# A change to a kernel

A Trainium2 kernel in raw Bass. Each change is traced through the code before it is run; then its result is given, and at the end why.

## The inputs

From the reference program:

~~~python
kernel_name = 'mk_sandwich_d1_jaxref_r4_d1c13b'
_drawn_inputs = setup_inputs
def setup_inputs(seed: int=0):
    np.random.seed(seed)
    _w = jnp.asarray
    def _L0_attn_setup():
        import jax, jax.numpy as jnp
        import numpy as np
        EMBED_DIM = 512
        NUM_HEADS = 16
        HEAD_DIM = EMBED_DIM // NUM_HEADS
        WINDOW = 128
        THETA = 10000.0
        def _rope_cos_sin(seq_len, dim, dtype):
            inv_freq = 1.0 / THETA ** (jnp.arange(0, dim, 2, dtype=jnp.float32) / dim)
            t = jnp.arange(seq_len, dtype=jnp.float32)
            angles = t[:, None] * inv_freq[None, :]
            angles = jnp.repeat(angles, 2, axis=-1)
            return (jnp.cos(angles).astype(dtype), jnp.sin(angles).astype(dtype))
        def _rotate_half(x):
            x2 = x.reshape(*x.shape[:-1], x.shape[-1] // 2, 2)
            rot = jnp.stack([-x2[..., 1], x2[..., 0]], axis=-1)
            return rot.reshape(x.shape)
        key = jax.random.key(seed)
        k1, k2, k3, k4 = jax.random.split(key, 4)
        x = jax.random.normal(k1, (2, 512, EMBED_DIM), dtype=jnp.float32)
        scale = 1.0 / np.sqrt(EMBED_DIM)
        W_qkv = jax.random.normal(k2, (EMBED_DIM, 3 * EMBED_DIM), dtype=jnp.float32) * scale
        W_out = jax.random.normal(k3, (EMBED_DIM, EMBED_DIM), dtype=jnp.float32) * scale
        b_out = jax.random.normal(k4, (EMBED_DIM,), dtype=jnp.float32) * 0.01
        return {'x': x, 'W_qkv': W_qkv, 'W_out': W_out, 'b_out': b_out}
    _L0_attn_in = _L0_attn_setup()
    def _L0_ffn_setup():
        import jax, jax.numpy as jnp
        import numpy as np
        D_MODEL = 512
        D_EXPERT = 2048
        EPS = 1e-08
        def ternary_quant(w):
            scale = jnp.mean(jnp.abs(w)) + EPS
            q = jnp.clip(jnp.round(w / scale), -1.0, 1.0) * scale
            return w + jax.lax.stop_gradient(q - w)
        key = jax.random.key(seed)
        k_x, k_up, k_gate, k_down = jax.random.split(key, 4)
        std_in = 1.0 / np.sqrt(D_MODEL)
        std_exp = 1.0 / np.sqrt(D_EXPERT)
        return {'x': jax.random.normal(k_x, (4, 512, D_MODEL), dtype=jnp.float32), 'W_up': jax.random.normal(k_up, (D_EXPERT, D_MODEL), dtype=jnp.float32) * std_in, 'W_gate': jax.random.normal(k_gate, (D_EXPERT, D_MODEL), dtype=jnp.float32) * std_in, 'W_down': jax.random.normal(k_down, (D_MODEL, D_EXPERT), dtype=jnp.float32) * std_exp}
    _L0_ffn_in = _L0_ffn_setup()
    _d = {'L0_attn_x': _L0_attn_in['x'], 'L0_attn_W_qkv': _L0_attn_in['W_qkv'], 'L0_attn_W_out': _L0_attn_in['W_out'], 'L0_attn_b_out': _L0_attn_in['b_out'], 'L0_ffn_W_up': _L0_ffn_in['W_up'], 'L0_ffn_W_gate': _L0_ffn_in['W_gate'], 'L0_ffn_W_down': _L0_ffn_in['W_down']}
    _x0 = _d['L0_attn_x']
    _d['L0_attn_x'] = jax.random.normal(jax.random.fold_in(jax.random.key(seed), 1), (2, 2048, 512), dtype=_x0.dtype)
    del _x0
    return _d
def setup_inputs(seed=0):
    import zlib
    import numpy as np
    out = dict(_drawn_inputs(seed))
    spreads = {}
    factors = {}
    for name, (base, spread) in spreads.items():
        noise = np.random.default_rng([zlib.crc32(name.encode()), seed]).standard_normal(out[name].shape)
        drawn = base * np.exp(spread * noise) if base else spread * noise
        out[name] = jnp.asarray(drawn.astype(out[name].dtype))
    for name, factor in factors.items():
        out[name] = (out[name] * factor).astype(out[name].dtype)
    return out
~~~

## The kernel

This version passes the check below. Parts that the changes do not touch are left out, as marked.

~~~python
from contextlib import ExitStack
import numpy as np
import concourse.bass as bass
from concourse import mybir
P = 128
F32 = mybir.dt.float32
F16 = mybir.dt.float16
I32 = mybir.dt.int32
ALU = mybir.AluOpType
ACT = mybir.ActivationFunctionType
AX = mybir.AxisListType
D = 512
H = 16
HD = D // H
WINDOW = P
F = 2048
BATCH, SEQ = 2, 2048
TOK = BATCH * SEQ
MT = 512
NM = TOK // MT
TT = MT // P
# ... lines 22 to 27 stand in the diff
QKV_SCALE = 32.0
P_SCALE = 2.0 ** 14
XN_SCALE = 2.0 ** 10
H_SCALE = 2.0 ** -3
# ... lines 32 to 45 stand in the diff
    [("Y", 1, (1, 2))],
    [("Y", 1, (3,)), ("Q", 3, (0,))],
    [("Q", 3, (1, 2, 3))],
    [("K", 3, (0, 1))],
    [("K", 3, (2, 3))],
    [("V", 3, (0, 1, 2))],
    [("V", 3, (3,)), ("Y", 2, (0, 1))],
# ... lines 53 to 67 left out
BEFORE = ([("T", k) for k in range(DC)]
          + [("Q", 0), ("K", 0), ("V", 0), ("Q", 1), ("K", 1)])
AFTER = [("OT", 3)] + [("Y", t) for t in range(TT)]
# ... lines 71 to 75 left out
class Plan:
    def __init__(self, of_previous, of_next):
# ... lines 78 to 82 left out
        self.jobs = []
        self.ends = [[] for _ in self.steps]
        for step in self.steps:
            for kind, idx, _ in step:
                if (kind, idx) not in self.jobs:
                    self.jobs.append((kind, idx))
        for job in self.jobs:
# ... lines 90 to 102 stand in the diff
    if isinstance(value, int) and value <= 0:
        return
    engine.wait_ge(semaphore, value)
def worked_out(engine, *values):
    return [v if isinstance(v, int) else engine.snap(engine.to_reg(v)) for v in values]
def settled(engine, semaphore):
    engine.wait_ge(semaphore, 1)
def layer(nc, x, w_qkv, w_out, b_out, w_up, w_gate, w_down, cos_t, sin_t, bands, ident_in, out):
    with ExitStack() as whole:
        X = whole.enter_context(nc.sbuf_tensor("X", [P, NM * TT, D], F32))
        ident = whole.enter_context(nc.sbuf_tensor("ident", [P, P], F32))
        minus_half = whole.enter_context(nc.sbuf_tensor("minus_half", [P, TT], F32))
        weights = whole.enter_context(nc.sbuf_tensor("weights", [P, D * F // P], F32))
        w_up_in = whole.enter_context(nc.semaphore("w_up_in"))
        partial = whole.enter_context(nc.sbuf_tensor("partial", [P, 3, PARTS], F32))
# ... lines 118 to 120 left out
def attention(nc, X, ident, minus_half, weights, w_up_in, w_up, partial,
              x, w_qkv, w_out, b_out, cos_t, sin_t, bands, ident_in):
    with ExitStack() as ctx:
        def sb(name, shape, dt=F32):
            return ctx.enter_context(nc.sbuf_tensor(name, shape, dt))
        def ps(name):
            return ctx.enter_context(nc.psum_tensor(name, [P, 512], F32))
        def sem(name):
            return ctx.enter_context(nc.semaphore(name))
# ... lines 130 to 132 left out
        cosT = sb("cosT", [P, MT])
        sinT = sb("sinT", [P, MT])
        band = sb("band", [P, 2 * P])
        band0 = sb("band0", [P, 2 * P])
# ... lines 137 to 148 left out
        split = sb("split", [P, 2, 2, MT], F16)
        Qp = sb("Qp", [P, 2, 4, MT], F16)
        Kp = sb("Kp", [P, 2, 4, MT], F16)
        Kc = sb("Kc", [P, H, P], F16)
        Vp = sb("Vp", [P, 2, TT, 4, 2 * HD], F16)
# ... lines 154 to 164 stand in the diff
        wmax, wmax_all, p2, p2_inv, p2_sq = (sb(n, [P, 1]) for n in ("wmax", "wmax_all", "p2", "p2_inv", "p2_sq"))
        wmax_parts = sb("wmax_parts", [P, 3])
        p2_bits = sb("p2_bits", [P, 1], I32)
# ... lines 168 to 183 stand in the diff
        cos_done, swap_done, v_hi_done, v_lo_done = (
            sem("cos_done"), sem("swap_done"), sem("v_hi_done"), sem("v_lo_done"))
        xnT_done, oT_done, y_copied = sem("xnT_done"), sem("oT_done"), sem("y_copied")
        sin_done, rot_done, r_hi_done, r_lo_done = sem("sin_done"), sem("rot_done"), sem("r_hi_done"), sem("r_lo_done")
        k_carried, v_carried = sem("k_carried"), sem("v_carried")
        x_stats, x_mv, x_var, x_rstd, xn_done = sem("x_stats"), sem("x_mv"), sem("x_var"), sem("x_rstd"), sem("xn_done")
        y_stats, y_mv, y_var, y_rstd = sem("y_stats"), sem("y_mv"), sem("y_var"), sem("y_rstd")
        z_done, x1_done = sem("z_done"), sem("x1_done")
        def emptied(engine, job, i):
            kind, idx = job
            i = tile_of(job, i)
            if kind in ("Q", "K"):
                at_least(engine, swap_done, 2 * (i * NG + idx) + (1 if kind == "Q" else 2))
            elif kind == "V":
                at_least(engine, v_lo_done, i * NG + idx + 1)
            elif kind == "OT":
                at_least(engine, oT_done, i * NG + idx + 1)
            elif kind == "T":
                at_least(engine, xnT_done, i * DC + idx + 1)
            elif kind == "Y":
                at_least(engine, y_copied, i * TT + idx + 1)
        block = ctx.enter_context(nc.Block())
        @block.sync
        def _(sp):
            x_tiles = x.rearrange("b (n p) d -> p (b n) d", p=P)
            sp.dma_start(X[:, 0:TT, :], x_tiles[:, 0:TT, :]).then_inc(x0_in, 16)
            sp.dma_start(ident[:], ident_in).then_inc(const_in, 16)
            for part in range(3):
                sp.dma_start(W[:, part], w_qkv[part].rearrange("(c p) n -> p c n", p=P)).then_inc(w_in[part], 16)
            sp.dma_start(band[:], bands[1]).then_inc(const_in, 16)
            sp.dma_start(cosT[:], cos_t[0]).then_inc(table_in, 16)
            sp.dma_start(sinT[:], sin_t[0]).then_inc(table_in, 16)
            sp.dma_start(band0[:], bands[0]).then_inc(band0_in, 16)
            sp.dma_start(X[:, TT:2 * TT, :], x_tiles[:, TT:2 * TT, :]).then_inc(x1_in, 16)
# ... lines 218 to 265 stand in the diff
            macro_tile(NM - 1, LAST)
        @block.gpsimd
        def _(pool):
            pool.memset(minus_half[:], -0.5).then_inc(set_up, 1)
# ... lines 270 to 272 left out
            def rstd_of_x(i):
                moments = worked_out(pool, TT * (i + 1))[0]
                settled(pool, set_up)
                pool.wait_ge(x_mv, moments)
                pool.tensor_scalar(var_x[:], mv_x[:, :, 1], EPS, None, ALU.add).then_inc(x_var, 1)
                pool.wait_ge(x_var, i + 1)
                pool.tensor_tensor(rstd_x[:], var_x[:], minus_half[:], ALU.pow).then_inc(x_rstd, 1)
            def rstd_of_y(i, t):
                n = i * TT + t + 1
                moments = worked_out(pool, n)[0]
                settled(pool, set_up)
                pool.wait_ge(y_mv, moments)
                pool.tensor_scalar(var_y[:, t:t + 1], mv_y[:, t, 1:2], EPS, None, ALU.add).then_inc(y_var, 1)
                pool.wait_ge(y_var, n)
                pool.tensor_tensor(rstd_y[:, t:t + 1], var_y[:, t:t + 1], minus_half[:, t:t + 1],
                                   ALU.pow).then_inc(y_rstd, 1)
            def rotate(i, g):
                n = 2 * (i * NG + g)
                def times_sin(a):
                    pool.wait_ge(swap_done, n + a + 1)
                    pool.tensor_tensor(swp[:, a, :], swp[:, a, :], sinT[:], ALU.mult).then_inc(sin_done, 1)
                def add(a):
                    pool.wait_ge(cos_done, n + a + 1)
                    pool.wait_ge(sin_done, n + a + 1)
                    pool.tensor_tensor(rot[:, a, :], rot[:, a, :], swp[:, a, :], ALU.add).then_inc(rot_done, 1)
                def low(a):
                    pool.wait_ge(r_hi_done, n + a + 1)
                    pool.tensor_tensor(split[:, a, 1], rot[:, a, :], split[:, a, 0], ALU.subtract).then_inc(r_lo_done, 1)
                times_sin(0)
                add(0)
                times_sin(1)
                low(0)
                add(1)
                low(1)
            def residual(i, t):
                pool.wait_ge(z_done, TT * i + t + 1)
                row = X[:, bass.ds(i * TT + t, 1), :]
                pool.tensor_tensor(row, row, y_sb[:, t:t + 1, :], ALU.add).then_inc(x1_done, 1)
            def macro_tile(i, plan):
                for g in range(NG):
                    if plan is not LAST and g == 1:
                        rstd_of_x(i + 1)
                    if plan is not FIRST:
                        rstd_of_y(i - 1, g)
                    if g < 2:
                        rotate(i, g + 2)
                    elif plan is not LAST:
                        rotate(i + 1, g - 2)
                    if plan is not FIRST:
                        residual(i - 1, g)
            rstd_of_x(0)
            pool.wait_ge(wmax_done, 1)
            pool.partition_all_reduce(wmax_all[:], wmax[:], P, bass.bass_isa.ReduceOp.max).then_inc(wmax_spread, 1)
            rotate(0, 0)
            rotate(0, 1)
            macro_tile(0, FIRST)
            with pool.Fori(1, NM - 1) as i:
                macro_tile(i, MIDDLE)
            macro_tile(NM - 1, LAST)
# ... lines 332 to 336 left out
        def _(act):
            def empty(job, i, number, bank):
                kind, g = job
                n = tile_of(job, i) * NG + g
                if kind == "V":
                    act.wait_ge(job_full, number + 1)
                    at_least(act, av_done, (n - 1) * STEPS)
                    at_least(act, v_carried, n - 1)
                    nc.scalar.activation(Vp[:, g % 2, :, :, 0:HD],
                                         J_ps[bank][:].rearrange("p (t h d) -> p t h d", t=TT, h=4),
                                         ACT.Copy).then_inc(v_hi_done, 1)
                elif kind == "OT":
                    act.wait_ge(job_full, number + 1)
                    nc.scalar.activation(oT[:, g, :], J_ps[bank][:], ACT.Copy).then_inc(oT_done, 1)
                elif kind == "T":
                    act.wait_ge(job_full, number + 1)
                    nc.scalar.activation(xnT[:, g, :], J_ps[bank][:], ACT.Identity,
                                         scale=w_scale[:]).then_inc(xnT_done, 1)
            def rotated_high(job, i):
                kind, g = job
                a = "QK".index(kind)
                n = tile_of(job, i) * NG + g
                act.wait_ge(rot_done, 2 * n + a + 1)
                at_least(act, (q_spilled, k_spilled)[a], 16 * n)
                nc.scalar.activation(split[:, a, 0], rot[:, a, :], ACT.Copy).then_inc(r_hi_done, 1)
# ... lines 362 to 379 stand in the diff
                    if u + 1 < UNITS or plan is not LAST:
                        exp(i, u + 1)
                    for job in plan.ends[u]:
                        n = plan.jobs.index(job)
                        empty(job, i, jobs_before(plan, i) + n, bank_of(plan, n))
                    p_high(i, u)
                    if u >= 2:
                        rotations = [(job, i) for job in plan.ends[u - 2]]
                    else:
                        rotations = [(job, i - 1) for job in MIDDLE.ends[u - 2]] if plan is not FIRST else []
                    for job, of in rotations:
                        if job[0] in ("Q", "K"):
# ... lines 392 to 398 stand in the diff
            rotated_high(("Q", 1), -1)
            rotated_high(("K", 1), -1)
            exp(0, 0)
            macro_tile(0, FIRST)
            with act.Fori(1, NM - 1) as i:
# ... lines 404 to 411 stand in the diff
                at = k // 2 * part
                nc.scalar.activation(unused[k % 2][:, at:at + part], weights[:, k * part:(k + 1) * part], ACT.Abs,
                                     accum_out=partial[:, 0, k:k + 1])
        @block.vector
        def _(dve):
            def layer_norm_stats(i, t):
                x_row = X[:, bass.ds(i * TT + t, 1), :]
# ... lines 419 to 425 left out
            def layer_norm(i, t):
                dve.wait_ge(x_rstd, i + 1)
                x_row = X[:, bass.ds(i * TT + t, 1), :]
                nc.vector.tensor_scalar(xn[:, t:t + 1, :], x_row, mv_x[:, t, 0:1], rstd_x[:, t:t + 1],
                                        ALU.subtract, ALU.mult).then_inc(xn_done, 1)
            def empty(job, i, number, bank):
                kind, g = job
                tile = tile_of(job, i)
                n = tile * NG + g
                if kind in ("Q", "K"):
                    a = 0 if kind == "Q" else 1
                    dve.wait_ge(job_full, number + 1)
                    dve.wait_ge(table_in, 32 * (tile + 1))
                    at_least(dve, r_lo_done, 2 * n + a - 1)
                    nc.vector.tensor_tensor(rot[:, a, :], J_ps[bank][:], cosT[:], ALU.mult).then_inc(cos_done, 1)
                    nc.vector.stream_shuffle(swp[:, a, :], J_ps[bank][:],
                                             [d ^ 1 for d in range(HD)]).then_inc(swap_done, 1)
                elif kind == "V":
                    dve.wait_ge(v_hi_done, n + 1)
                    nc.vector.tensor_tensor(Vp[:, g % 2, :, :, HD:2 * HD],
                                            J_ps[bank][:].rearrange("p (t h d) -> p t h d", t=TT, h=4),
                                            Vp[:, g % 2, :, :, 0:HD], ALU.subtract).then_inc(v_lo_done, 1)
                elif kind == "Y":
                    dve.wait_ge(job_full, number + 1)
# ... lines 450 to 460 stand in the diff
                    e = nc.vector.tensor_tensor_reduce(
                        out=prob[:, u % 4, h, :], in0=S_ps[u % 2][:, h * 2 * P:(h + 1) * 2 * P],
                        in1=(band0 if first_tile else band)[:], scale=neg_score_scale[:], scalar=3.0e38,
                        op0=ALU.add, op1=ALU.min, accum_out=peak[:, u % 4, h:h + 1])
# ... lines 465 to 490 stand in the diff
                nc.vector.tensor_copy(Kc[:, 4 * g:4 * g + 4, :], Kp[:, g % 2, :, MT - P:MT]).then_inc(k_carried, 1)
            def carry_v(i, g):
                dve.wait_ge(av_done, (i * NG + g) * STEPS + 2)
                nc.vector.tensor_copy(Vc[:, 4 * g:4 * g + 4, :], Vp[:, g % 2, TT - 1, :, :]).then_inc(v_carried, 1)
# ... lines 495 to 502 left out
            def y_normalise(i, t):
                dve.wait_ge(y_rstd, i * TT + t + 1)
                nc.vector.tensor_scalar(y_sb[:, t, :], y_sb[:, t, :], mv_y[:, t, 0:1], rstd_y[:, t:t + 1],
                                        ALU.subtract, ALU.mult).then_inc(z_done, 1)
            def macro_tile(i, plan):
                for u in range(UNITS):
                    g, s = u // STEPS, u % STEPS
                    if u + 2 < UNITS or plan is not LAST:
                        logits(i, u + 2)
                    for job in plan.ends[u]:
# ... lines 513 to 522 stand in the diff
                        carry_v(i, g)
                    if plan is not LAST:
                        if 4 <= u < 4 + TT:
                            if u == 4:
                                dve.wait_ge(x1_in if plan is FIRST else x_rest_in, 16)
# ... lines 528 to 546 left out
            for part in range(3):
                dve.wait_ge(w_in[part], 16)
# ... lines 549 to 551 left out
            nc.vector.tensor_reduce(wmax[:], wmax_parts[:], AX.X, ALU.max).then_inc(wmax_done, 1)
# ... lines 553 to 558 left out
            nc.vector.reciprocal(p2_inv[:], p2[:]).then_inc(scales, 1)
            nc.vector.tensor_tensor(p2_sq[:], p2[:], p2[:], ALU.mult).then_inc(scales, 1)
            nc.vector.tensor_scalar(o_scale[:], p2[:], 1.0 / (QKV_SCALE * P_SCALE), None, ALU.mult).then_inc(scales, 1)
            dve.wait_ge(scales, 4)
            nc.vector.tensor_scalar(w_scale[:], p2_inv[:], QKV_SCALE, None, ALU.mult).then_inc(scales, 1)
            nc.vector.tensor_scalar(neg_score_scale[:], p2_sq[:], -float(np.float32(HD ** -0.5)) / QKV_SCALE ** 2,
                                    None, ALU.mult).then_inc(scales, 1)
            dve.wait_ge(scales, 7)
            dve.wait_ge(const_in, 32)
# ... lines 568 to 574 stand in the diff
            with dve.Fori(1, NM - 1) as i:
# ... lines 576 to 586 stand in the diff
            for t in range(TT):
                y_normalise(i, t)
        @block.tensor
        def _(pe):
            def score(i, u):
                g, t, pair = u // STEPS % NG, u // 2 % TT, u % 2
# ... lines 593 to 597 left out
                for h in range(2):
# ... lines 599 to 603 left out
                        e = pe.matmul(S_ps[u % 2][:, at + P:at + 2 * P], q, Kp[:, g % 2, head, 0:P],
                                      start=True, stop=True)
                    else:
# ... lines 607 to 636 stand in the diff
                i = tile_of((kind, g), i)
                dst = J_ps[bank]
                e = None
                if kind == "V":
                    if 0 in chunks:
                        pe.wait_ge(xnT_done, DC * (i + 1))
# ... lines 643 to 647 left out
                if kind in ("Q", "K"):
                    s = "QK".index(kind)
                    if 0 in chunks:
                        pe.wait_ge(xnT_done, DC * (i + 1))
# ... lines 652 to 655 left out
                if kind == "Y":
                    if 0 in chunks:
                        pe.wait_ge(oT_done, NG * (i + 1))
# ... lines 659 to 662 left out
                if kind == "OT":
                    pe.wait_ge(o_norm, (i * NG + g + 1) * TT)
# ... lines 665 to 668 left out
                for t in range(TT):
                    e = pe.transpose(dst[:, t * P:(t + 1) * P], src[t], ident[:])
                return e
# ... lines 672 to 683 stand in the diff
            def macro_tile(i, plan):
                for u in range(UNITS):
                    if u + 2 < UNITS or plan is not LAST:
# ... lines 687 to 697 stand in the diff
            pe.wait_ge(set_up, 3)
# ... lines 699 to 719 stand in the diff
        def sb(name, shape, dt=F32):
            return ctx.enter_context(nc.sbuf_tensor(name, shape, dt))
        ternary = [sb("up_q", [P, DC, F], F16), sb("gate_q", [P, DC, F], F16), sb("down_q", [P, FC, D], F16)]
# ... lines 723 to 743 left out
        def ps(name):
            return ctx.enter_context(nc.psum_tensor(name, [P, 512], F32))
        def sem(name):
            return ctx.enter_context(nc.semaphore(name))
        U_ps, G_ps = [ps("U0"), ps("U1")], [ps("G0"), ps("G1")]
        Y_ps = [ps(f"Y{t}") for t in range(TT)]
        up_done, gate_done, sig_done, su_done, hid_done = (
            sem("up_done"), sem("gate_done"), sem("sig_done"), sem("su_done"), sem("hid_done"))
# ... lines 752 to 773 left out
        def _(pool):
            def rstd_of_x(m):
                moments = worked_out(pool, TT * (m + 1))[0]
                settled(pool, x_mv)
                pool.wait_ge(x_mv, moments)
                pool.tensor_scalar(var_x[:], mv_x[:, :, 1], EPS, None, ALU.add).then_inc(x_var, 1)
                pool.wait_ge(x_var, m + 1)
                pool.tensor_tensor(rstd_x[:], var_x[:], minus_half[:], ALU.pow).then_inc(x_rstd, 1)
# ... lines 782 to 967 left out
def quantise(nc, ternary, w_mean, sig_scale, y_scale, y_scale_sq, weights_up, partial, weights):
    COUNT = D * F
    WIDTH = COUNT // P
    with ExitStack() as ctx:
        def sb(name, shape, dt=F32):
            return ctx.enter_context(nc.sbuf_tensor(name, shape, dt))
# ... lines 974 to 982 left out
        (w_gate_in, w_gate_rest_in, w_down_in, w_down_rest_in, ones_set, partial_done, summed,
         total_done, mean_done, thresholds, below_done, ternary_done, prod_done) = (
            ctx.enter_context(nc.semaphore(n)) for n in names)
# ... lines 986 to 1005 left out
        def _(act):
            part = WIDTH // PARTS
# ... lines 1008 to 1070 left out
def kernel(L0_attn_x, L0_attn_W_qkv, L0_attn_W_out, L0_attn_b_out, L0_ffn_W_up, L0_ffn_W_gate, L0_ffn_W_down):
    import concourse.bacc as bacc
    from concourse.bass_utils import run_bass_kernel_spmd
    cos_t, sin_t = rope_tables()
# ... lines 1075 to 1094 left out
~~~

## The check

Each version is built for the chip and then run in the instruction-level simulator with its race detector on. The run must end, and the outputs must be finite and agree with the reference within bounds. A version can fail by a data race, a semaphore race, a deadlock, NaN or inf, wrong values, a read of memory that it has not written, or a refusal by the build. The simulator fills memory that was never written with NaN and refuses most reads of bytes that still belong to an earlier tile. The race detector takes semaphore waits and drains, with what follows from them, as order. Queue order serves between TensorE's matmuls and transposes, except in the row-tile case below; on another engine it does not order a compute instruction's write after an earlier compute instruction's read, whatever the distance. It also counts as data races, when nothing orders them, two engines on one PSUM bank and 32-partition quadrant, reads included; two matmuls from different row tiles of one tiling mode into one bank and quadrant; and two Pool instructions in which different Q7 cores both read or both write the same 16 partitions, the cores being counted from each operand's start partition. A wait on an engine's compute instruction covers its earlier compute instructions. Most reads of SBUF or PSUM bytes last written under another tensor's name are refused, padding included.

## Change 1, to the kernel above

~~~diff
--- before.py
+++ after.py
@@ -22,6 +22,9 @@
 DC = D // P
 NG = H // 4
 STEPS = TT * 2
+LAG = 3
+TURNED = 4
+BANKS = 4
 UNITS = NG * STEPS
 PER_BATCH = SEQ // MT
 EPS = 1e-5
@@ -32,14 +35,14 @@
 PARTS = 16
 NEG = -1.0e38
 FILLER = [
+    [("Q", 2, (0,))],
+    [("Q", 2, (1, 2, 3))],
+    [("K", 2, (0, 1))],
+    [("K", 2, (2, 3)), ("OT", 3, ())],
     [("V", 1, (0, 1))],
     [("V", 1, (2, 3))],
-    [("OT", 3, ())],
     [("Y", 0, (0, 1))],
-    [("Y", 0, (2, 3)), ("Q", 2, (0,))],
-    [("Q", 2, (1, 2, 3))],
-    [("K", 2, (0, 1))],
-    [("K", 2, (2, 3))],
+    [("Y", 0, (2, 3))],
     [("V", 2, (0, 1))],
     [("V", 2, (2, 3))],
     [("Y", 1, (0,))],
@@ -90,13 +93,13 @@
             self.ends[max(s for s, step in enumerate(self.steps) for p in step if p[:2] == job)].append(job)
         assert self.jobs == [job for jobs in self.ends for job in jobs]
 FIRST, MIDDLE, LAST = Plan(False, True), Plan(True, True), Plan(True, False)
-assert len(MIDDLE.jobs) % 2 == 0 and FIRST.jobs[-2:] == MIDDLE.jobs[-2:]
+assert len(MIDDLE.jobs) % BANKS == 0 and FIRST.jobs[-BANKS:] == MIDDLE.jobs[-BANKS:]
 def jobs_before(plan, i):
     if plan is FIRST:
         return len(BEFORE)
     return len(BEFORE) + len(FIRST.jobs) - len(MIDDLE.jobs) + i * len(MIDDLE.jobs)
 def bank_of(plan, n):
-    return (len(BEFORE) + (0 if plan is FIRST else len(FIRST.jobs)) + n) % 2
+    return (len(BEFORE) + (0 if plan is FIRST else len(FIRST.jobs)) + n) % BANKS
 def tile_of(job, i):
     return i - 1 if is_behind(job) else i + 1 if is_ahead(job) else i
 def at_least(engine, semaphore, value):
@@ -154,11 +157,10 @@
         Vc = sb("Vc", [P, H, 2 * HD], F16)
         prob = sb("prob", [P, 4, 2, 2 * P])
         peak = sb("peak", [P, 4, 2])
-        rsum = sb("rsum", [P, 2, 4])
+        rsum = sb("rsum", [P, 4, 4])
         rinv = sb("rinv", [P, 2, 4])
-        p_hi = sb("p_hi", [P, 2, 4, P], F16)
-        p_lo = sb("p_lo", [P, 2, 4, P], F16)
-        o_raw = sb("o_raw", [P, 2, 4, HD])
+        parts = sb("parts", [P, TURNED, 2, 4 * P], F16)
+        turned = weights[:, 3 * DC * D:].bitcast(F16).rearrange("p (u c q) -> p u c q", u=TURNED, c=8)
         o_n = sb("o_n", [P, NG, TT, 4, HD])
         oT = sb("oT", [P, NG, MT])
         y_sb = sb("y_sb", [P, TT, D])
@@ -168,16 +170,15 @@
         w_scale, neg_score_scale, o_scale = (sb(n, [P, 1]) for n in ("w_scale", "neg_score_scale", "o_scale"))
         spill = nc.dram_tensor("spill", [2, 2, P, MT], F16).ap()
         S_ps = [ps("S0"), ps("S1")]
-        PT_ps = [ps("PT0"), ps("PT1")]
         O_ps = [ps("O0"), ps("O1")]
-        J_ps = [ps("J0"), ps("J1")]
+        J_ps = [ps(f"J{b}") for b in range(BANKS)]
         x0_in, x1_in, x_rest_in, wo_in = sem("x0_in"), sem("x1_in"), sem("x_rest_in"), sem("wo_in")
         w_in = [sem(f"w_{part}_in") for part in "qkv"]
         const_in, bias_in, table_in, band0_in = sem("const_in"), sem("bias_in"), sem("table_in"), sem("band0_in")
         q_spilled, k_spilled, q_packed, k_packed = sem("q_spilled"), sem("k_spilled"), sem("q_packed"), sem("k_packed")
         set_up, wmax_parts_done, wmax_done, wmax_spread, scales = (
             sem("set_up"), sem("wmax_parts_done"), sem("wmax_done"), sem("wmax_spread"), sem("scales"))
-        score_done, logit_done, exp_done, pt_done = sem("score_done"), sem("logit_done"), sem("exp_done"), sem("pt_done")
+        score_done, logit_done, exp_done, p_turned = sem("score_done"), sem("logit_done"), sem("exp_done"), sem("p_turned")
         p_hi_done, p_lo_done, av_done = sem("p_hi_done"), sem("p_lo_done"), sem("av_done")
         o_read, o_inv, o_norm = sem("o_read"), sem("o_inv"), sem("o_norm")
         job_full = sem("job_full")
@@ -218,48 +219,75 @@
             sp.dma_start(Wo[:], w_out.rearrange("(c p) n -> p c n", p=P)).then_inc(wo_in, 16)
             sp.dma_start(bias_bc[:], b_out.rearrange("(a n) -> a n", a=1).to_broadcast([P, D])).then_inc(bias_in, 16)
             sp.dma_start(X[:, 2 * TT:, :], x_tiles[:, 2 * TT:, :]).then_inc(x_rest_in, 16)
-            def pack(i, g):
+            def turn(i, u):
+                split_done, unread = worked_out(sp, i * UNITS + u + 1, i * UNITS + u + 1 - TURNED)
+                settled(sp, const_in)
+                at_least(sp, av_done, unread)
+                sp.wait_ge(p_lo_done, split_done)
+                sp.dma_start_transpose(out=turned[:, u % TURNED],
+                                       in_=parts[:, u % TURNED].rearrange("p s k -> p (s k)")).then_inc(p_turned, 16)
+            def spill_q(i, g):
                 n = i * NG + g
-                q_split, k_split, packed_before, written, scored, carried = worked_out(
-                    sp, 2 * n + 1, 2 * n + 2, 64 * n, 16 * (n + 1), (n - 1) * STEPS, n - 1)
+                q_split, packed_before = worked_out(sp, 2 * n + 1, 64 * n)
                 sp.wait_ge(r_lo_done, q_split)
                 at_least(sp, q_packed, packed_before)
                 sp.dma_start(spill[0].rearrange("s p t -> p s t"), split[:, 0]).then_inc(q_spilled, 16)
+            def pack_q(i, g):
+                n = i * NG + g
+                written, scored = worked_out(sp, 16 * (n + 1), (n - 1) * STEPS)
                 sp.wait_ge(q_spilled, written)
                 at_least(sp, score_done, scored)
                 for row, part in enumerate((0, 0, 1, 1)):
                     sp.dma_start(Qp[row * HD:(row + 1) * HD, g % 2],
                                  spill[0, part].rearrange("(h d) t -> d h t", h=4)).then_inc(q_packed, 16)
+            def spill_k(i, g):
+                n = i * NG + g
+                k_split, packed_before = worked_out(sp, 2 * n + 2, 64 * n)
                 sp.wait_ge(r_lo_done, k_split)
                 at_least(sp, k_packed, packed_before)
                 sp.dma_start(spill[1].rearrange("s p t -> p s t"), split[:, 1]).then_inc(k_spilled, 16)
+            def pack_k(i, g):
+                n = i * NG + g
+                written, scored, carried = worked_out(sp, 16 * (n + 1), (n - 1) * STEPS, n - 1)
                 sp.wait_ge(k_spilled, written)
+                at_least(sp, score_done, scored)
                 at_least(sp, k_carried, carried)
                 for row, part in enumerate((0, 1, 0, 1)):
                     sp.dma_start(Kp[row * HD:(row + 1) * HD, g % 2],
                                  spill[1, part].rearrange("(h d) t -> d h t", h=4)).then_inc(k_packed, 16)
+            moves = {0: (spill_q, 1, 0), 1: (pack_q, 1, 0), 2: (spill_k, 1, 0), 3: (pack_k, 1, 0),
+                     4: (spill_q, 2, 0), 5: (spill_k, 2, 0), 7: (pack_q, 2, 0), 8: (pack_k, 2, 0),
+                     16: (spill_q, 3, 0), 17: (pack_q, 3, 0), 18: (spill_k, 3, 0), 19: (pack_k, 3, 0),
+                     24: (spill_q, 0, 1), 25: (pack_q, 0, 1), 26: (spill_k, 0, 1), 27: (pack_k, 0, 1)}
             def macro_tile(i, plan):
-                pack(i, 2)
-                pack(i, 3)
-                if plan is LAST:
-                    sp.wait_ge(job_full, jobs_before(plan, i) + plan.jobs.index(("V", 3)) + 1)
-                    sp.dma_start(weights[:].rearrange("p (c n) -> p c n", n=F),
-                                 w_up.rearrange("(c p) n -> p c n", p=P)).then_inc(w_up_in, 16)
-                    return
-                rotations, next_tile = worked_out(sp, 2 * NG * (i + 1), i + 1)
-                used = worked_out(sp, i * UNITS + (NG - 1) * STEPS + 2)[0]
-                sp.wait_ge(cos_done, rotations)
-                sp.wait_ge(sin_done, rotations)
-                sp.dma_start(cosT[:], row(cos_t, next_tile)).then_inc(table_in, 16)
-                sp.dma_start(sinT[:], row(sin_t, next_tile)).then_inc(table_in, 16)
-                pack(i + 1, 0)
-                sp.wait_ge(logit_done, used)
-                sp.dma_start(band0[:], row(bands, next_tile)).then_inc(band0_in, 16)
-                pack(i + 1, 1)
+                for u in range(UNITS):
+                    turn(i, u)
+                    if u in moves:
+                        move, g, ahead = moves[u]
+                        if not (ahead and plan is LAST):
+                            move(i + ahead, g)
+                    if plan is not LAST and u == 19:
+                        rotations, next_tile = worked_out(sp, 2 * NG * (i + 1), i + 1)
+                        sp.wait_ge(cos_done, rotations)
+                        sp.wait_ge(sin_done, rotations)
+                        sp.dma_start(cosT[:], row(cos_t, next_tile)).then_inc(table_in, 16)
+                        sp.dma_start(sinT[:], row(sin_t, next_tile)).then_inc(table_in, 16)
+                    if plan is not LAST and u == 28:
+                        used, next_tile = worked_out(sp, i * UNITS + (NG - 1) * STEPS + 2, i + 1)
+                        sp.wait_ge(logit_done, used)
+                        sp.dma_start(band0[:], row(bands, next_tile)).then_inc(band0_in, 16)
+                    if plan is LAST and u == UNITS - 1:
+                        sp.wait_ge(job_full, jobs_before(plan, i) + plan.jobs.index(("V", 3)) + 1)
+                        sp.dma_start(weights[:, 0:3 * DC * D].rearrange("p (c n) -> p c n", n=F),
+                                     w_up[0:3 * P].rearrange("(c p) n -> p c n", p=P)).then_inc(w_up_in, 16)
+                        sp.wait_ge(av_done, NM * UNITS)
+                        sp.dma_start(weights[:, 3 * DC * D:], w_up[3 * P:]).then_inc(w_up_in, 16)
             def row(t, n):
                 return t[bass.ds(n, 1)].rearrange("a p k -> (a p) k")
-            pack(0, 0)
-            pack(0, 1)
+            spill_q(0, 0)
+            pack_q(0, 0)
+            spill_k(0, 0)
+            pack_k(0, 0)
             macro_tile(0, FIRST)
             with sp.Fori(1, NM - 1) as i:
                 macro_tile(i, MIDDLE)
@@ -362,18 +390,17 @@
             def exp(i, u):
                 act.wait_ge(logit_done, i * UNITS + u + 1)
                 if u % 2 == 0:
-                    at_least(act, o_inv, i * (UNITS // 2) + u // 2 - 1)
+                    at_least(act, o_inv, i * (UNITS // 2) + u // 2 - 3)
                 for h in range(2):
                     col = 2 * (u % 2) + h
                     e = nc.scalar.activation(prob[:, u % 4, h, :], prob[:, u % 4, h, :], ACT.Exp,
                                              bias=peak[:, u % 4, h:h + 1], scale=-1.0,
-                                             accum_out=rsum[:, u // 2 % 2, col:col + 1])
+                                             accum_out=rsum[:, u // 2 % 4, col:col + 1])
                 e.then_inc(exp_done, 1)
             def p_high(i, u):
-                act.wait_ge(pt_done, i * UNITS + u + 1)
-                at_least(act, av_done, i * UNITS + u - 1)
-                nc.scalar.activation(p_hi[:, u % 2, :, :],
-                                     PT_ps[u % 2][:].rearrange("p (a k) -> p a k", a=4),
+                act.wait_ge(exp_done, i * UNITS + u + 1)
+                at_least(act, p_turned, 16 * (i * UNITS + u + 1 - TURNED))
+                nc.scalar.activation(parts[:, u % TURNED, 0, :], prob[:, u % 4].rearrange("p h k -> p (h k)"),
                                      ACT.Copy, scale=P_SCALE).then_inc(p_hi_done, 1)
             def macro_tile(i, plan):
                 for u in range(UNITS):
@@ -392,7 +419,7 @@
                             rotated_high(job, of)
             act.wait_ge(scales, 7)
             for n, job in enumerate(BEFORE):
-                empty(job, -1, n, n % 2)
+                empty(job, -1, n, n % BANKS)
                 if job == ("V", 0):
                     rotated_high(("Q", 0), -1)
                     rotated_high(("K", 0), -1)
@@ -404,8 +431,8 @@
                 macro_tile(i, MIDDLE)
             macro_tile(NM - 1, LAST)
             done = jobs_before(LAST, NM - 1) + len(LAST.jobs)
-            empty(AFTER[0], NM, done, done % 2)
-            act.wait_ge(w_up_in, 16)
+            empty(AFTER[0], NM, done, done % BANKS)
+            act.wait_ge(w_up_in, 32)
             part = D * F // P // PARTS
             unused = [t[:].rearrange("p c n -> p (c n)").bitcast(F16) for t in (xn, xnT)]
             for k in range(PARTS):
@@ -450,11 +477,11 @@
                     nc.vector.tensor_tensor(y_sb[:, g, :], J_ps[bank][:], bias_bc[:], ALU.add).then_inc(y_copied, 1)
             def logits(i, u):
                 first_tile = u // 2 % TT == 0
-                scored, transposed, bands_in = worked_out(
+                scored, halved, bands_in = worked_out(
                     dve, i * UNITS + u + 1, i * UNITS + u - 3, 16 * (i + 1 + u // UNITS))
                 settled(dve, x0_in)
                 dve.wait_ge(score_done, scored)
-                at_least(dve, pt_done, transposed)
+                at_least(dve, p_lo_done, halved)
                 if first_tile and u % 2 == 0:
                     dve.wait_ge(band0_in, bands_in)
                 for h in range(2):
@@ -465,26 +492,25 @@
                 e.then_inc(logit_done, 1)
             def p_low(i, u):
                 dve.wait_ge(p_hi_done, i * UNITS + u + 1)
-                at_least(dve, av_done, i * UNITS + u - 1)
-                nc.vector.scalar_tensor_tensor(p_lo[:, u % 2, :, :],
-                                               PT_ps[u % 2][:].rearrange("p (a k) -> p a k", a=4), P_SCALE,
-                                               p_hi[:, u % 2, :, :], ALU.mult, ALU.subtract).then_inc(p_lo_done, 1)
+                nc.vector.scalar_tensor_tensor(parts[:, u % TURNED, 1, :], prob[:, u % 4].rearrange("p h k -> p (h k)"),
+                                               P_SCALE, parts[:, u % TURNED, 0, :],
+                                               ALU.mult, ALU.subtract).then_inc(p_lo_done, 1)
             def normalise(i, k, plan=None):
                 tile = i * (UNITS // 2) + k
                 g, t = k // TT, k % TT
-                dve.wait_ge(av_done, 2 * tile + 2)
-                nc.vector.tensor_reduce(
-                    o_raw[:, k % 2, :, :],
-                    O_ps[k % 2][:, 0:4 * 2 * HD].rearrange("p (h s d) -> p h d s", h=4, s=2),
-                    AX.X, ALU.add).then_inc(o_read, 1)
-                nc.vector.reciprocal(rinv[:, k % 2, :], rsum[:, k % 2, :]).then_inc(o_inv, 1)
-                dve.wait_ge(o_read, tile + 1)
-                dve.wait_ge(o_inv, tile + 1)
                 if t == 0 and plan is not FIRST:
                     before = jobs_before(plan, i)
                     dve.wait_ge(job_full, before + plan.jobs.index(("OT", 3)) + 1 if g == NG - 1 else before)
+                dve.wait_ge(av_done, 2 * tile + 2)
+                nc.vector.tensor_reduce(
+                    o_n[:, g, t, :, :],
+                    O_ps[k % 2][:, 0:4 * 2 * HD].rearrange("p (h s d) -> p h d s", h=4, s=2),
+                    AX.X, ALU.add).then_inc(o_read, 1)
+                nc.vector.reciprocal(rinv[:, k % 2, :], rsum[:, k % 4, :]).then_inc(o_inv, 1)
+                dve.wait_ge(o_read, tile + 1)
+                dve.wait_ge(o_inv, tile + 1)
                 nc.vector.scalar_tensor_tensor(
-                    o_n[:, g, t, :, :], o_raw[:, k % 2, :, :], o_scale[:],
+                    o_n[:, g, t, :, :], o_n[:, g, t, :, :], o_scale[:],
                     rinv[:, k % 2, :].unsqueeze(2).to_broadcast([P, 4, HD]), ALU.mult, ALU.mult).then_inc(o_norm, 1)
             def carry_k(i, g):
                 dve.wait_ge(score_done, (i * NG + g) * STEPS + 2)
@@ -513,10 +539,10 @@
                         n = plan.jobs.index(job)
                         empty(job, i, jobs_before(plan, i) + n, bank_of(plan, n))
                     p_low(i, u)
-                    if u % 2 == 0 and u > 0:
-                        normalise(i, u // 2 - 1, plan)
-                    if u == 0 and plan is not FIRST:
-                        normalise(i - 1, UNITS // 2 - 1)
+                    if u % 2 == 0 and u >= LAG + 1:
+                        normalise(i, (u - LAG - 1) // 2, plan)
+                    if u % 2 == 0 and u < LAG + 1 and plan is not FIRST:
+                        normalise(i - 1, UNITS // 2 + (u - LAG - 1) // 2)
                     if s == 3:
                         carry_k(i, g)
                     if s == 5:
@@ -568,7 +594,7 @@
             dve.wait_ge(bias_in, 16)
             dve.wait_ge(set_up, 3)
             for n, job in enumerate(BEFORE):
-                empty(job, -1, n, n % 2)
+                empty(job, -1, n, n % BANKS)
             logits(0, 0)
             logits(0, 1)
             macro_tile(0, FIRST)
@@ -576,11 +602,12 @@
                 macro_tile(i, MIDDLE)
             macro_tile(NM - 1, LAST)
             i = NM - 1
+            normalise(i, UNITS // 2 - 2)
             normalise(i, UNITS // 2 - 1)
             done = jobs_before(LAST, i) + len(LAST.jobs)
             dve.wait_ge(x1_done, TT * (NM - 1))
             for n, job in enumerate(AFTER):
-                empty(job, NM, done + n, (done + n) % 2)
+                empty(job, NM, done + n, (done + n) % BANKS)
                 if job[0] == "Y":
                     y_statistics(i, job[1])
                     y_moments(i, job[1])
@@ -607,30 +634,23 @@
                         e = pe.matmul(S_ps[u % 2][:, at:at + 2 * P], q, Kp[:, g % 2, head, (t - 1) * P:(t + 1) * P],
                                       start=True, stop=True)
                 e.then_inc(score_done, 1)
-            def transpose_probs(i, u):
-                pe.wait_ge(exp_done, i * UNITS + u + 1)
-                at_least(pe, p_lo_done, i * UNITS + u - 1)
-                for a in range(4):
-                    e = pe.transpose(PT_ps[u % 2][:, a * P:(a + 1) * P],
-                                     prob[:, u % 4, a // 2, (a % 2) * P:(a % 2 + 1) * P], ident[:])
-                e.then_inc(pt_done, 1)
             def weighted_values(i, u):
                 g, t, pair = u // STEPS, u // 2 % TT, u % 2
                 tile = i * (UNITS // 2) + u // 2
                 if u % STEPS == 0:
                     pe.wait_ge(v_lo_done, i * NG + g + 1)
-                pe.wait_ge(p_lo_done, i * UNITS + u + 1)
+                pe.wait_ge(p_turned, 16 * (i * UNITS + u + 1))
                 if pair == 0:
                     at_least(pe, o_read, tile - 1)
                 for h in range(2):
                     head = 2 * pair + h
                     dst = O_ps[u // 2 % 2][:, head * 2 * HD:(head + 1) * 2 * HD]
-                    for n, (key_tile, part) in enumerate(((0, p_hi), (1, p_hi), (0, p_lo), (1, p_lo))):
+                    for n, (key_tile, part) in enumerate(((0, 0), (1, 0), (0, 1), (1, 1))):
                         if t == 0 and key_tile == 0:
                             v = Vc[:, 4 * g + head, :]
                         else:
                             v = Vp[:, g % 2, t - 1 + key_tile, head, :]
-                        e = pe.matmul(dst, part[:, u % 2, 2 * h + key_tile, :], v, start=(n == 0), stop=(n == 3))
+                        e = pe.matmul(dst, turned[:, u % TURNED, 4 * part + 2 * h + key_tile, :], v, start=(n == 0), stop=(n == 3))
                 e.then_inc(av_done, 1)
             def work(piece, i, bank):
                 kind, g, chunks = piece
@@ -672,12 +692,12 @@
             def fill(piece, i, plan):
                 n = plan.jobs.index(piece[:2])
                 if 0 in piece[2] or not piece[2]:
-                    if n >= 2:
-                        emptied(pe, plan.jobs[n - 2], i)
+                    if n >= BANKS:
+                        emptied(pe, plan.jobs[n - BANKS], i)
                     elif plan is FIRST:
-                        emptied(pe, BEFORE[n - 2], -1)
+                        emptied(pe, BEFORE[n - BANKS], -1)
                     else:
-                        emptied(pe, MIDDLE.jobs[n - 2], i - 1)
+                        emptied(pe, MIDDLE.jobs[n - BANKS], i - 1)
                 e = work(piece, i, bank_of(plan, n))
                 if e is not None:
                     e.then_inc(job_full, 1)
@@ -687,11 +707,10 @@
                         score(i, u + 2)
                     for piece in plan.steps[u]:
                         fill(piece, i, plan)
-                    transpose_probs(i, u)
-                    if u > 0:
-                        weighted_values(i, u - 1)
+                    if u >= LAG:
+                        weighted_values(i, u - LAG)
                     elif plan is not FIRST:
-                        weighted_values(i - 1, UNITS - 1)
+                        weighted_values(i - 1, UNITS + u - LAG)
             pe.wait_ge(const_in, 32)
             for part in range(3):
                 pe.wait_ge(w_in[part], 16)
@@ -699,21 +718,22 @@
             pe.wait_ge(wo_in, 16)
             whole_jobs = {"Q": (0, 1, 2, 3), "K": (0, 1, 2, 3), "V": (0, 1, 2, 3), "Y": (0, 1, 2, 3)}
             for n, job in enumerate(BEFORE):
-                if n >= 2:
-                    emptied(pe, BEFORE[n - 2], -1)
-                work((*job, whole_jobs.get(job[0], ())), -1, n % 2).then_inc(job_full, 1)
+                if n >= BANKS:
+                    emptied(pe, BEFORE[n - BANKS], -1)
+                work((*job, whole_jobs.get(job[0], ())), -1, n % BANKS).then_inc(job_full, 1)
             score(0, 0)
             score(0, 1)
             macro_tile(0, FIRST)
             with pe.Fori(1, NM - 1) as i:
                 macro_tile(i, MIDDLE)
             macro_tile(NM - 1, LAST)
-            weighted_values(NM - 1, UNITS - 1)
+            for u in range(UNITS - LAG, UNITS):
+                weighted_values(NM - 1, u)
             done = jobs_before(LAST, NM - 1) + len(LAST.jobs)
             for n, job in enumerate(AFTER):
-                before = (LAST.jobs + AFTER)[len(LAST.jobs) + n - 2]
-                emptied(pe, before, NM if before in AFTER and n >= 2 else NM - 1)
-                work((*job, whole_jobs.get(job[0], ())), NM, (done + n) % 2).then_inc(job_full, 1)
+                before = (LAST.jobs + AFTER)[len(LAST.jobs) + n - BANKS]
+                emptied(pe, before, NM if before in AFTER and n >= BANKS else NM - 1)
+                work((*job, whole_jobs.get(job[0], ())), NM, (done + n) % BANKS).then_inc(job_full, 1)
 def ffn(nc, X, ident, minus_half, weights, partial, w_gate, w_down, out):
     FC = F // P
     with ExitStack() as ctx:
~~~

### Trace

1. Hunks in order.
- Constants: `LAG`, `TURNED` and `BANKS` are added.
- `FILLER`: Q2/K2 move to steps 0-3, OT3 to step 3, V1 to steps 4-5, Y0 to steps 6-7.
- `bank_of`: modulo 4.
- Buffers: `rsum` has four slots. `parts` and `turned` (a view of `weights`) replace `p_hi`, `p_lo`, `o_raw`.
- PSUM: the PT banks go, J grows to 4. `p_turned` replaces `pt_done`.
- sync: `turn` (DMA transpose), split spill/pack moves, `w_up` loaded in two DMAs.
- scalar: `exp` and `p_high` work from `prob`, and `w_up_in` is awaited at 32.
- vector: `logits` waits on `p_lo_done`, `p_low` writes `parts`, `normalise` runs in place on `o_n` with lag 3.
- tensor: transposes removed, weighted values lag 3 units, job lookback 4.

2. PSUM: S0-1, O0-1, J0-3 make 8 banks of 2 KiB, the whole of PSUM. PT's two banks went to J, so the count is unchanged.

3. The `turned` view: `weights` has 512*2048/128 = 8192 fp32 columns and `3 * DC * D` = 6144. The remaining 2048 columns are 4096 f16 = 4*8*128, which fits. Might `Wo` live there? Its allocation is left out. However, the removed code loaded all of `weights` after V3 of the last tile, while Y jobs in `AFTER` still read `Wo`, so an overlap would already have broken the passing version. `W` with three parts of 2048 columns stays below 6144. Closed.

4. Transpose layout: a row of `parts[:, slot]` is s*512 + h*256 + k. Blocks of 128 number 4s + 2h + key_tile, and the reader takes `4 * part + 2 * h + key_tile`. The type is 2-byte, the issuer is SP and the destination is SBUF, within the Trainium skill's DMA page limits. All transposes sit on SP, one stream.

5. Slot reuse. `p_high(u)` waits `p_turned` >= 16*(u-3), so unit u-4 has left `parts`. `turn(u)` waits `av_done` >= u-3, so unit u-4 of `turned` has been read. `logits(u)` overwrites `prob[u % 4]` after `p_lo_done` >= u-3; `p_low(u-4)` is the last reader and follows `p_high(u-4)`. `rsum[k % 4]`: `exp` of an even u needs `o_inv` >= u/2-3, i.e. tile k-4 inverted. These close.

6. Can a wait on `p_turned` be met early? `turn(u+1)` waits `p_lo_done` and `av_done`, not the completion of `turn(u)`. `p_high(u)` only proves unit u-4 landed, so units u-3 to u may be in flight together on one semaphore. PE waits `p_turned >= 16*(n+1)` while later turns may be adding. The Trainium skill's DMA page says two DMAs in flight sharing one semaphore can fill the count early, and completion is not FIFO per issuing engine. On silicon this is a hazard; whether the simulator orders one queue's completions the printed lines do not show. Kept open as possible.

7. `settled(sp, const_in)` waits for 1 while two DMAs raise `const_in`. Before the first turn, SP has passed `spill_q(0,0)`, which waits `r_lo_done`. That depends on DVE's Q0 work, after DVE's `wait_ge(const_in, 32)`. Both increments have landed. Closed.

8. First tile, `FILLER` order. With `FIRST`, Y and OT3 are behind jobs and absent. Q2 ends at step 1 and K2 at step 3. ACT takes `plan.ends[u - 2]`: Q2's high half at u=3, K2's at u=5. Pool's `macro_tile(0, FIRST)` at g=0 skips `rstd_of_y` and goes straight to `rotate(0, 2)`. SP does `spill_q(2)` at u=4 and `spill_k(2)` at u=5; both need only those rotations and the packing of groups 0 and 1. `pack_q(2)` at 7 needs `score_done` >= 8, and score 7 is issued in PE's iteration 5. `pack_k(2)` needs `k_carried` >= 1, from u=3. No cycle in tile 0.

9. Middle tile, i=1. The Pool program is not in the diff. For g=0 it runs, in order, `rstd_of_y(i - 1, g)`, then `rotate(i, g + 2)`, then `residual(i - 1, g)`. So `rstd_of_y(0, 0)` comes first: n = 1, `pool.wait_ge(y_mv, moments)` with moments 1. Who raises `y_mv` to 1? The moments are those of row tile 0 of `y_sb`, and DVE fills that in `empty` for ("Y", 0). The bodies of the statistics functions are left out, but they need `y_sb`, whose row is first written by `tensor_tensor(y_sb[:, g, :], J_ps[bank][:], bias_bc[:], ALU.add)`. The tail code shows the same order: empty Y, then `y_statistics`, `y_moments`.

10. When is Y0 of tile 0 emptied? Y is a behind job: `AFTER` holds `("Y", t)` for the last tile, and Pool uses i-1. In `MIDDLE` the new `FILLER` places Y0 at steps 6 and 7, so `MIDDLE.ends[7]` holds it. DVE empties it in iteration u=7 of i=1, after `p_low` of units 0 to 6.

11. When does ACT need the rotation? At i=1, u=3, `rotations` is `plan.ends[1]` = [("Q", 2)]. `rotated_high` has n = 1*4+2 = 6 and waits `rot_done` >= 13. Rotations before `rotate(1, 2)` cover n = 0 to 5, giving `rot_done` = 12. The 13th comes from `add(0)` inside `rotate(1, 2)`, which stands behind `rstd_of_y(0, 0)` on Pool. So ACT stops at u=3 until `y_mv` reaches 1.

12. Can DVE reach iteration 7 meanwhile? ACT has issued `exp(1, 4)` and `p_high(1, 3)` by then, but not `p_high(1, 4)`, which is in its iteration 4. DVE's `p_low(1, 4)` waits `p_hi_done` >= 1*32+4+1 = 37, while the counter stands at 36. DVE stops in iteration 4, three iterations before emptying Y0. No other code raises `p_hi_done` or `rot_done`.

13. The circle: Pool waits `y_mv` (after Y0, DVE iteration 7); DVE waits `p_hi_done` (ACT iteration 4); ACT waits `rot_done` (Pool, after `y_mv`). Would timing open it? Each link is an in-order instruction stream with a wait, so no schedule does. Cross-check with the old table: Y0 ended at step 4 and Q2 at step 5, so ACT asked for Q2 only at u=7, after DVE's iteration 4 had made Y0 available. That agrees with the old version running. The reorder inverted Y0 and Q2 while Pool kept its order.

14. Remaining places. In `normalise` the wait for OT3's job at t=0, g=3 concerns `o_n` being overwritten; OT3 now fills at step 3, well before. `w_up_in` at 32 is the total of its two DMAs, and the second follows `av_done` >= NM*UNITS, so `turned` is free. The tail loops `weighted_values` for u = 29 to 31 and normalises the last two tiles, matching lag 3.

15. Ranking. The three-engine circle at the start of tile 1 is certain on every schedule. The shared `p_turned` count is possible earlier, in tile 0, but rests on how same-queue DMA completions are ordered by the detector. The forecast is a hang: the run stops in the first `MIDDLE` tile with Pool in `rstd_of_y`, ACT in `rotated_high` and DVE in `p_low`.

Verdict before the run: it deadlocks (chance of passing: 4 in 100).

### Result

The version failed with a semaphore race.

~~~text
SemaphoreRace: SP (I-87) increments semaphore 124:p_turned from 16 to 32 and is not ordered after PE (I-4473)'s wait for it >= 16, which can be met by SP (I-81) (incremented it to 16) and also by this update: on hardware the wait may pass after either.
~~~

## Trying a fix

Step 6 names this race: SP I-87, the next `turn`, lifts `p_turned` from 16 to 32 unordered after I-81 or PE I-4473's wait. Each slot needs its own semaphore. Steps 9 to 13 hold behind it: `rotate(i, 2)` must precede `rstd_of_y(i - 1, 0)`.

~~~diff
--- before.py
+++ after.py
@@ -179,5 +179,6 @@
         set_up, wmax_parts_done, wmax_done, wmax_spread, scales = (
             sem("set_up"), sem("wmax_parts_done"), sem("wmax_done"), sem("wmax_spread"), sem("scales"))
-        score_done, logit_done, exp_done, p_turned = sem("score_done"), sem("logit_done"), sem("exp_done"), sem("p_turned")
+        score_done, logit_done, exp_done = sem("score_done"), sem("logit_done"), sem("exp_done")
+        p_turned = [sem(f"p_turned{slot}") for slot in range(TURNED)]
         p_hi_done, p_lo_done, av_done = sem("p_hi_done"), sem("p_lo_done"), sem("av_done")
         o_read, o_inv, o_norm = sem("o_read"), sem("o_inv"), sem("o_norm")
@@ -226,5 +227,5 @@
                 sp.wait_ge(p_lo_done, split_done)
                 sp.dma_start_transpose(out=turned[:, u % TURNED],
-                                       in_=parts[:, u % TURNED].rearrange("p s k -> p (s k)")).then_inc(p_turned, 16)
+                                       in_=parts[:, u % TURNED].rearrange("p s k -> p (s k)")).then_inc(p_turned[u % TURNED], 16)
             def spill_q(i, g):
                 n = i * NG + g
@@ -341,5 +342,5 @@
                     if plan is not LAST and g == 1:
                         rstd_of_x(i + 1)
-                    if plan is not FIRST:
+                    if plan is not FIRST and g > 0:
                         rstd_of_y(i - 1, g)
                     if g < 2:
@@ -348,4 +349,6 @@
                         rotate(i + 1, g - 2)
                     if plan is not FIRST:
+                        if g == 0:
+                            rstd_of_y(i - 1, g)
                         residual(i - 1, g)
             rstd_of_x(0)
@@ -400,5 +403,5 @@
             def p_high(i, u):
                 act.wait_ge(exp_done, i * UNITS + u + 1)
-                at_least(act, p_turned, 16 * (i * UNITS + u + 1 - TURNED))
+                at_least(act, p_turned[u % TURNED], 16 * (i * (UNITS // TURNED) + u // TURNED))
                 nc.scalar.activation(parts[:, u % TURNED, 0, :], prob[:, u % 4].rearrange("p h k -> p (h k)"),
                                      ACT.Copy, scale=P_SCALE).then_inc(p_hi_done, 1)
@@ -640,5 +643,5 @@
                 if u % STEPS == 0:
                     pe.wait_ge(v_lo_done, i * NG + g + 1)
-                pe.wait_ge(p_turned, 16 * (i * UNITS + u + 1))
+                pe.wait_ge(p_turned[u % TURNED], 16 * (i * (UNITS // TURNED) + u // TURNED + 1))
                 if pair == 0:
                     at_least(pe, o_read, tile - 1)
~~~

A slot's next increment comes from `turn(u + 4)`, which follows PE's wait through `av_done` and ACT's through `p_lo_done`. Each slot gains 8 turns per tile, so the counts match. Pool now rotates Q2 and K2 before it needs Y0, which opens the circle. Three more semaphores are taken. The remaining risk is in left-out lines: the later `FILLER` steps with lag 3, and where the vector engine takes Y0's statistics. A pass is somewhat more likely than not. Chance of passing: 57 in 100.

The patched version passed the check.

The run confirms that the patches together pass; the patched version was not run on a chip. Semaphores per slot cure the race and keep several transposes in flight. In exchange, three more semaphores are taken, and in each tile after the first Pool starts `rstd_of_y(i - 1, 0)` only after `rotate(i, 2)`. No run shows the circle or tests the Pool hunk alone, so its need rests on the trace.

## Why change 1 failed

In tile 0 the `turn` of unit 1 waits for no use of unit 0: its `av_done` bound is 1+1-4 = -2, which `at_least` skips. `spill_q(0, 1)`, which stands between the two turns, waits only for rotation and packing.

The rule for DMAs that share a semaphore: an increment that a wait did not count is safe only when it is ordered after the wait, or after the increments that the wait counted. Before the change PE itself raised `pt_done` by one, in its own order.

A chip could be harmed too. The Trainium skill's DMA page says that two DMAs in flight on one semaphore can fill the count before the earlier one has landed, as observed on trn2. PE could then read stale bytes of `turned`.

The trace in hindsight. Step 6 found the mechanism and left it open: "whether the simulator orders one queue's completions the printed lines do not show". The check's text takes semaphore waits and drains as order, and names queue order only between TensorE instructions. Nothing is ordered across the engines over which a DMA's packets may be spread. Evaluating unit 1's `av_done` bound would have closed the step as a race.

Step 5 also closed too soon. It says that `p_high(u)` waits `p_turned` >= 16*(u-3), "so unit u-4 has left `parts`". On the shared semaphore the turns of units u-3 to u-1 can help to fill that count, so it proves no such thing, and step 6 repeats it in "only proves unit u-4 landed". In the patched version the slot's own semaphore makes the claim true.

Step 15 then ranked the race as merely "possible" and put the circle of tile 1 above it, although it admitted that the race comes in tile 0. For this checker it is met first.

The circle of steps 9 to 13 recounts correctly: `rot_done` 12 against 13, and `p_hi_done` 36 against 37. It was never run, since the race stopped the version earlier. The patched version does not have it, because `rotate(i, 2)` stands ahead of `rstd_of_y(i - 1, 0)` on Pool.

To carry over. When a change lets several DMAs be in flight on one semaphore, check for each intermediate wait whether every DMA whose increment it does not count is ordered after that wait or after the increments that it counted. If one is ordered after neither, the wait is a race for this checker, and on the chip it can pass before the counted DMAs have landed.
